# A change to a kernel

A Trainium2 kernel in raw Bass. Each change is traced through the code before it is run; then its result is given, and at the end why.

## The inputs

From the reference program:

~~~python
kernel_name = 'mk_decoder_preln_d2_seqx_r8_7d42bb'
~~~

The reference program's inputs, by name, type and shape:

~~~text
x: float32 [2, 512, 128]
ctx_1024: float32 [2, 77, 128]
L0_attn_Wq: float32 [128, 128]
L0_attn_bq: float32 [128]
L0_attn_Wk: float32 [128, 128]
L0_attn_bk: float32 [128]
L0_attn_Wv: float32 [128, 128]
L0_attn_bv: float32 [128]
L0_attn_Wo: float32 [128, 128]
L0_attn_bo: float32 [128]
L0_attn_sample_idx: int32 [256]
L0_xattn_Wq: float32 [128, 128]
L0_xattn_bq: float32 [128]
L0_xattn_Wk: float32 [128, 128]
L0_xattn_bk: float32 [128]
L0_xattn_Wv: float32 [128, 128]
L0_xattn_bv: float32 [128]
L0_xattn_Wo: float32 [128, 128]
L0_xattn_bo: float32 [128]
L0_ffn_router_weight: float32 [16, 128]
L0_ffn_e_bias: float32 [16]
L0_ffn_gate_w: float32 [16, 64, 128]
L0_ffn_up_w: float32 [16, 64, 128]
L0_ffn_down_w: float32 [16, 128, 64]
L0_ffn_sh_gate_w: float32 [128, 128]
L0_ffn_sh_up_w: float32 [128, 128]
L0_ffn_sh_down_w: float32 [128, 128]
L1_attn_w_r: float32 [128, 128]
L1_attn_w_k: float32 [128, 128]
L1_attn_w_v: float32 [128, 128]
L1_attn_w_g: float32 [128, 128]
L1_attn_w_o: float32 [128, 128]
L1_attn_time_maa_k: float32 [128]
L1_attn_time_maa_v: float32 [128]
L1_attn_time_maa_r: float32 [128]
L1_attn_time_maa_g: float32 [128]
L1_attn_time_decay: float32 [16]
L1_attn_time_faaaa: float32 [16]
L1_attn_ln_g: float32 [128]
L1_attn_ln_b: float32 [128]
L1_xattn_W_q: float32 [128, 128]
L1_xattn_b_q: float32 [128]
L1_xattn_W_k: float32 [128, 128]
L1_xattn_b_k: float32 [128]
L1_xattn_W_v: float32 [128, 128]
L1_xattn_b_v: float32 [128]
L1_xattn_W_o: float32 [128, 128]
L1_xattn_b_o: float32 [128]
L1_ffn_router_w: float32 [4, 128]
L1_ffn_rn_g: float32 [128]
L1_ffn_rn_b: float32 [128]
L1_ffn_w1: float32 [4, 128, 256]
L1_ffn_ln_g: float32 [4, 256]
L1_ffn_ln_b: float32 [4, 256]
L1_ffn_w2: float32 [4, 256, 128]
L1_ffn_on_g: float32 [128]
L1_ffn_on_b: float32 [128]
~~~

## The kernel

This version passes the check below. Parts that the changes do not touch are left out, as marked.

~~~python
from contextlib import ExitStack
import concourse.bass as bass
from concourse import mybir
ALU = mybir.AluOpType
ACT = mybir.ActivationFunctionType
AXX = mybir.AxisListType.X
F32 = mybir.dt.float32
BF16 = mybir.dt.bfloat16
F32R = mybir.dt.float32r
I32 = mybir.dt.int32
U32 = mybir.dt.uint32
P = 128
D = 128
B, S = 2, 512
T = B * S
NT = T // P
CB = S // P
H, HD = 16, 8
# ... lines 19 to 21 left out
G = H // 4
NC = 77
NCP = NC + 1
# ... lines 25 to 27 left out
CW = 103
KP = 3 * CW
E, EG = 16, 4
NM = 9
FE, FH = 4, 256
# ... lines 33 to 35 left out
COLS = ["a_bq", "a_bk", "x0_bq", "x0_bk", "x1_bq", "x1_bk", "maa_k", "maa_v", "maa_r", "maa_g",
        "td", "rn_g", "rn_b", "hn_g", "hn_b"]
COL = {n: i for i, n in enumerate(COLS)}
NCOL = len(COLS) + 16
# ... lines 40 to 44 left out
def build(nc, x, sidx, consts, small, selx, bdx, cols, rows, wa, wb, ctxt, wm, rw, wr, tdrow, urow, w1, w2, rwf, ebias, out):
    with ExitStack() as ctx:
        def sb(name, shape, dt=F32):
            return ctx.enter_context(nc.sbuf_tensor(name, shape, dt))
        made = {}
        def s(name):
            if name not in made:
                made[name] = ctx.enter_context(nc.semaphore(name))
            return made[name]
        ps = ctx.enter_context(nc.psum_tensor("ps", [P, 8, 512], F32))
        cst = sb("cst", [P, 6 * P + 512])
        ident, ones, inv_s = cst[:, 0:P], cst[:, P:2 * P], cst[:, 2 * P:3 * P]
# ... lines 57 to 62 left out
        before4 = sm[:, 52:68].rearrange("p (a b) -> p a b", a=4)
# ... lines 64 to 66 left out
        colsb = sb("colsb", [P, NCOL])
# ... lines 68 to 72 left out
        w1_sb = wm_sb[:, 0:FE * FH]
        w2_sb = wm_sb[:, FE * FH:FE * FH + 8 * P]
# ... lines 75 to 79 left out
        half = sb("half", [P, 256])
# ... lines 81 to 92 left out
        xnT = sb("xnT", [P, B, S + 1])
# ... lines 94 to 96 left out
        big = sb("big", [P, 8192])
        sel_sb = KT[:, 0, :].bitcast(BF16)
        QT = big[:, 7168:8192].rearrange("p (b n) -> p b n", b=B)
        aux = sb("aux", [P, 4096])
        st = sb("st", [P, NT, 6])
        mv = sb("mv", [P, NT, 2])
        veps = sb("veps", [P, NT])
        rstd = sb("rstd", [P, NT])
# ... lines 105 to 110 left out
        Qp_f, Qp = sb2("Qp", [P, G, T])
        bd_f, bd = sb2("bd", [P, 4096])
# ... lines 113 to 126 left out
        Wtab = sb("Wtab", [P, H, P])
# ... lines 128 to 133 left out
        def xnchunk(c):
            return xnT[:, c // CB, 1 + (c % CB) * P:1 + (c % CB + 1) * P]
# ... lines 136 to 178 left out
        V_BANK, SUM_BANK, OUT_BANK = (4, 6), (5, 7), (5, 4)
# ... lines 180 to 186 left out
        den = sb("den", [P, NT])
        comb = bd_f[:, 2560:3584].rearrange("p (c q n) -> p c q n", c=NT, q=4)
        combT = aux[:, 3072:4096].rearrange("p (b n) -> p b n", b=B)
        pairsel = sb("pairsel", [P, 2 * P])
        hs = [Qp_f[:, i // 2, (i % 2) * S:(i % 2 + 1) * S] for i in range(8)] + [bd_f[:, 0:S]] + \
             [big[:, 4096 + i * S:4096 + (i + 1) * S] for i in range(8)] + [bd_f[:, 2048:2048 + S]]
# ... lines 193 to 197 left out
        Rbd = bd_f[:, :].rearrange("p (b j t) -> p b j t", b=B, j=4)
        KTr = Ql_f
        Pr = big[:, 4096:8192].rearrange("p (i h t) -> p i h t", i=2, h=H)
        Rw = aux[:, 0:1024].rearrange("p (b n) -> p b n", b=B)
        Ktm = aux[:, 1024:2048].rearrange("p (c n) -> p c n", c=NT)
        GT = aux[:, 2048:3072].rearrange("p (b n) -> p b n", b=B)
        Vx = big[:, 0:4096].rearrange("p (i h n) -> p i h n", i=2, h=H)
        gv = sb("gv", [P, B, CB * H])
        gn = sb("gn", [P, B, CB * H])
        gy = sb("gy", [P, B, CB * H])
        gx = [attnT[:, 0, :], KT[:, 0, :]]
        yc = aux[:, 3072:4096].rearrange("p (b n) -> p b n", b=B)
        St = sb("St", [P, 2, D])
# ... lines 211 to 236 stand in the diff
                sp.dma_start(x_tm[:, b * CB:(b + 1) * CB, :], x_v[:, b * CB:(b + 1) * CB, :]).then_inc(s(f"x_in{b}"), 16)
                if b == 0:
                    sp.dma_start(cst[:, :], consts).then_inc(s("in_first"), 16)
                    sp.dma_start(sidx_i, sidx).then_inc(s("in_first"), 16)
                    sp.dma_start(sm[:, :], small).then_inc(s("in_first"), 16)
            sp.dma_start(wa_sb[:, :], wa).then_inc(s("in_attn"), 16)
            sp.dma_start(colsb[:, :], cols).then_inc(s("in_attn"), 16)
            sp.dma_start(rowsb[:, :], rows).then_inc(s("in_attn"), 16)
# ... lines 245 to 254 left out
            sp.dma_start(rw_sb[:, E:E + FE], rwf).then_inc(s("in_last"), 16)
            sp.wait_ge(s("x_up"), NT)
            sp.dma_start(sel_sb, selx).then_inc(s("in_sel"), 16)
            for b in range(B):
                sp.wait_ge(s(f"dn_ps{b}"), NM)
            sp.dma_start(w1_sb, w1).then_inc(s("in_late"), 16)
            sp.dma_start(w2_sb, w2).then_inc(s("in_late"), 16)
            for b in range(B):
                sp.wait_ge(s("final"), b + 1)
                sp.dma_start(out_v[:, b * CB:(b + 1) * CB, :], otm[:, b * CB:(b + 1) * CB, :]).then_inc(s("stored"), 16)
# ... lines 265 to 271 left out
        def _(pe):
            mm, tr = nc.tensor.matmul, nc.tensor.transpose
            def keep_warm(n, bank, cols=512):
                for _ in range(n):
                    mm(ps[:, bank, 0:cols], const16[:, 0:P], const16[:, 0:cols], start=True, stop=True)
            def turn_batch(k, b, bank):
                for j in range(CB):
                    pe.wait_ge(s("xn"), NT * k + CB * b + j + 1)
                    i = tr(ps[:, bank, j * P:(j + 1) * P], xn_tm[:, CB * b + j, :], ident)
                i.then_inc(s("xnT_ps"), 1)
# ... lines 282 to 460 left out
            def context(l, k, pairs):
# ... lines 462 to 468 left out
                def natural(b, r):
                    j, u = r // 2, r % 2
                    bank, done = (6, 4)[r % 2] if b else pairs[r % len(pairs)], 16 * l + 8 * b
# ... lines 472 to 482 left out
                    for v in range(2):
                        rows = slice(32 * (2 * u + v), 32 * (2 * u + v) + 32)
# ... lines 485 to 491 left out
                def scores(b, c, g):
                    n, rows, cols = 12 * b + 4 * c + g, slice(32 * g, 32 * g + 32), slice(c * CW, (c + 1) * CW)
# ... lines 494 to 629 left out
            def expand(m):
# ... lines 631 to 636 left out
                rows = slice(32 * q, 32 * q + E)
# ... lines 638 to 703 left out
            def r_scores(c):
# ... lines 705 to 707 left out
                for q in range(4):
                    rows = slice(32 * q, 32 * q + 32)
# ... lines 710 to 744 left out
            def r_spread(b):
                pe.wait_ge(s("r_rs"), b + 1)
                for j in range(CB):
                    i = mm(ps[:, 6 + b, j * P:(j + 1) * P], gx[b][:, j * P:(j + 1) * P],
                           ident, start=True, stop=True)
# ... lines 750 to 757 left out
            for c in range(NT + 1):
                if c < NT:
                    r_scores(c)
                if c == 0:
                    r_project_rows(0)
                    pe.wait_ge(s("r_vt"), 1)
                    turn_batch(3, 1, 7)
# ... lines 765 to 774 left out
                if c == CB + 1:
                    r_mean(0)
                if c == CB + 2:
                    r_variance(0)
# ... lines 779 to 796 stand in the diff
            keep_warm(1, 6)
            natural(0, 3)
            max_transpose(0, 0)
            keep_warm(2, 6)
            turn_batch(4, 1, 5)
            keep_warm(1, 6)
# ... lines 803 to 806 left out
            keep_warm(1, 6)
            natural(0, 6)
            keep_warm(1, 6)
            natural(0, 7)
            max_transpose(0, 2)
            keep_warm(1, 6)
# ... lines 813 to 897 stand in the diff
            def copy_batch(k, b, bank):
                act.wait_ge(s("xnT_ps"), 2 * k + b + 1)
                A(xnT[:, b, 1:S + 1], ps[:, bank, :], ACT.Copy).then_inc(s("xnT"), 1)
            def ln_copy(k):
                for b in range(B):
# ... lines 903 to 905 left out
                    A(xnT[:, b, 1:S + 1], ps[:, 6 + b, :], ACT.Copy).then_inc(s("xnT"), 1)
            ln_copy(0)
            for b in range(B):
                act.wait_ge(s("xsamp_ps"), b + 1)
                A(xsamp[:, b, :], ps[:, b, 0:NS], ACT.Copy).then_inc(s("xsamp"), 1)
            act.wait_ge(s("in_attn"), 16 * 3)
            for b in range(B):
                act.wait_ge(s("ks_ps"), b + 1)
                A(KsT[:, b, :], ps[:, 2 + b, 0:NS], ACT.Identity, bias=col("a_bk")).then_inc(s("ks"), 1)
            for b in range(B):
                act.wait_ge(s("ks"), b + 1)
                A(Ksh[:, b, :], KsT[:, b, :], ACT.Copy).then_inc(s("ksh"), 1)
            for b in range(B):
                act.wait_ge(s("a_q_ps"), b + 1)
                A(QT[:, b, :], ps[:, 4 + b, :], ACT.Identity, bias=col("a_bq")).then_inc(s("a_q"), 1)
                act.wait_ge(s("a_q"), b + 1)
                A(Qh[:, b, :], QT[:, b, :], ACT.Copy).then_inc(s("a_qh"), 1)
# ... lines 923 to 940 left out
            def pre_copies():
                for i, (l, kind) in enumerate(PRE_ORDER):
                    act.wait_ge(s("pre_ps"), i + 1)
                    if kind == "k":
                        act.wait_ge(s("bkm"), 2)
                        src = ps[:, 6, 0:B * NCP].rearrange("p (b n) -> p b n", b=B)[:, :, 0:NC]
# ... lines 947 to 1060 left out
            def r_keys(b):
                act.wait_ge(s("r_pj_ps"), 4 * b + 2)
                A(KTr[:, b, :], ps[:, (5, 7)[b], :], ACT.Copy).then_inc(s("r_kt"), 1)
            def r_values(b):
                act.wait_ge(s("r_pj_ps"), 4 * b + 4)
                A(V_tm[:, CB * b:CB * b + CB, :], ps[:, 7, :].rearrange("p (c d) -> p c d", c=CB),
                  ACT.Copy).then_inc(s("r_vt"), 1)
# ... lines 1068 to 1070 left out
            def r_sum(b):
                act.wait_ge(s("y_ps"), 4 * CB * (b + 1))
                A(yc[:, b, :], ps[:, 6 + b, :], ACT.Copy).then_inc(s("r_y"), 1)
# ... lines 1074 to 1077 left out
            A(rwgb[:, 0:FE], rw_sb[:, E:E + FE], ACT.Copy, scale=col("rn_g")).then_inc(s("rwgb"), 1)
            A(rwgb[:, FE:2 * FE], rw_sb[:, E:E + FE], ACT.Copy, scale=col("rn_b")).then_inc(s("rwgb"), 1)
# ... lines 1080 to 1082 left out
            r_blocks(0, 1)
            r_values(0)
            copy_batch(3, 1, 7)
            r_blocks(1, 0)
# ... lines 1087 to 1131 stand in the diff
            chain = [0]
            def link(ins):
                chain[0] += 1
                ins.then_inc(s("dve_chain"), 1)
                dve.wait_ge(s("dve_chain"), chain[0])
            def ln_stats(k, b):
                cs = range(CB * b, CB * b + CB)
                for c in cs:
                    wait_x(dve, k, c)
                    i = V.bn_stats(st[:, c, :], x_tm[:, c, :])
                link(i)
                for c in cs:
                    i = V.bn_aggr(mv[:, c, :], st[:, c, :])
                link(i)
                V.tensor_scalar(veps[:, CB * b:CB * b + CB], mv[:, CB * b:CB * b + CB, 1], 1e-5, None,
                                ALU.add).then_inc(s("veps"), 1)
            def ln_norm(k, b):
                dve.wait_ge(s("rstd"), 2 * k + b + 1)
                for c in range(CB * b, CB * b + CB):
                    V.tensor_scalar(xn_tm[:, c, :], x_tm[:, c, :], mv[:, c, 0:1], rstd[:, c:c + 1],
                                    ALU.subtract, ALU.mult).then_inc(s("xn"), 1)
            def add_residual(bank, b, sem, ops):
                dve.wait_ge(s(ops), b + 1)
                cs = slice(CB * b, CB * b + CB)
                V.tensor_tensor(x_tm[:, cs, :], ps[:, bank, :].rearrange("p (c d) -> p c d", c=CB), x_tm[:, cs, :],
                                ALU.add).then_inc(s(sem), CB)
# ... lines 1158 to 1265 left out
            def take_max(l, b, r, pairs):
                j, u = r // 2, r % 2
                bank = (6, 4)[r % 2] if b else pairs[r % len(pairs)]
                dve.wait_ge(s("x_s_ps"), 2 * (16 * l + 8 * b + r + 1))
                V.tensor_reduce(mxp[:, b, j, 64 * u:64 * u + 64:HD].rearrange("p (v h) -> p v h", v=2),
                                ps[:, bank:bank + 2, 0:4 * NC].rearrange("p v (h n) -> p v h n", n=NC),
                                AXX, ALU.max).then_inc(s("x_mx"), 1)
            def context(l, xbk, after):
                def normalise(b, halves):
                    dve.wait_ge(s("x_sum"), 24 * l + 12 * b + 12)
                    for h in halves:
                        half_of = slice(h * 256, h * 256 + 256)
                        src, r = ps[:, SUM_BANK[b], half_of], rsx[:, half_of]
                        if l == 0:
                            link(V.tensor_scalar(r, src, 1e-9, None, ALU.add))
                            src = r
                        link(V.reciprocal(r, src))
# ... lines 1283 to 1285 left out
                def add_output(b):
                    dve.wait_ge(s("x_op_ps"), 4 * l + 2 * b + 2)
                    dve.wait_ge(s("xb"), xbk + b + 1)
                    cs = slice(CB * b, CB * b + CB)
                    V.tensor_tensor(x_tm[:, cs, :], ps[:, OUT_BANK[b], :].rearrange("p (c d) -> p c d", c=CB), x_tm[:, cs, :],
# ... lines 1291 to 1296 stand in the diff
                normalise(1, (0,))
                ln_norm(after, 0)
                normalise(1, (1,))
                return add_output
# ... lines 1301 to 1308 left out
            ln_norm(1, 1)
            for r in range(2, 8):
                take_max(0, 0, r, (0, 2))
            add_output = context(0, 2, 2)
            product(0)
            add_output(1)
            ln_stats(2, 1)
# ... lines 1316 to 1340 left out
            def rank_of(vals, cnt, dst, before, t1, t2):
                me = vals.unsqueeze(3).broadcast_to([P, NT, cnt, cnt])
                other = vals.unsqueeze(2).broadcast_to([P, NT, cnt, cnt])
                bm = before.unsqueeze(1).broadcast_to([P, NT, cnt, cnt])
                V.tensor_tensor(t1, other, me, ALU.is_gt)
                link(V.tensor_tensor(t2, other, me, ALU.is_equal))
                link(V.tensor_tensor(t2, t2, bm, ALU.mult))
                link(V.tensor_tensor(t1, t1, t2, ALU.add))
                link(V.reduce_sum(dst, t1, AXX))
            c1 = rt[:, :, 32:48].rearrange("p c (a b) -> p c a b", a=4)
            c2 = rt[:, :, 48:64].rearrange("p c (a b) -> p c a b", a=4)
# ... lines 1352 to 1385 left out
            def add_moe(b):
                dve.wait_ge(s(f"dn_ps{b}"), NM)
                cs = slice(CB * b, CB * b + CB)
# ... lines 1389 to 1425 left out
            def r_scale(b):
# ... lines 1427 to 1431 left out
                wide = [P, CB * H, HD]
# ... lines 1433 to 1441 left out
            for m in range(NT):
# ... lines 1443 to 1445 left out
                for q in range(4):
                    dve.wait_ge(s("r_s_ps"), 4 * m + q + 1)
                    if m >= 2 and q == 0:
                        dve.wait_ge(s("y_ps"), 4 * (m - 1))
                    V.tensor_tensor(Pr[:, m % 2, 4 * q:4 * q + 4, :], ps[:, q, :].rearrange("p (h t) -> p h t", h=4),
                                    Wtab[:, 4 * q:4 * q + 4, :], ALU.mult).then_inc(s("r_p"), 1)
                if m == 0:
                    r_decay_keys(0)
                if j < CB - 1:
# ... lines 1455 to 1464 left out
                    else:
                        dve.wait_ge(s("state"), k)
                        V.scalar_tensor_tensor(out=St[:, k % 2, :], in0=St[:, (k - 1) % 2, :], scalar=w128, in1=Um[:, :],
                                               op0=ALU.mult, op1=ALU.add).then_inc(s("state"), 1)
                if m == 0:
# ... lines 1470 to 1475 stand in the diff
                    r_variance(0)
            def add_recurrence(b):
                dve.wait_ge(s("r_op_ps"), b + 1)
                cs = slice(CB * b, CB * b + CB)
                V.tensor_tensor(x_tm[:, cs, :], ps[:, 4 + b, :].rearrange("p (c d) -> p c d", c=CB), x_tm[:, cs, :],
                                ALU.add).then_inc(s("x_up"), CB)
# ... lines 1482 to 1485 left out
            ln_stats(4, 0)
            r_scale(1)
            ln_norm(4, 0)
            r_gate(1)
            add_recurrence(1)
            ln_stats(4, 1)
            take_max(1, 0, 0, (0, 2))
            take_max(1, 0, 1, (0, 2))
            ln_norm(4, 1)
# ... lines 1495 to 1580 stand in the diff
                link(i)
# ... lines 1582 to 1608 stand in the diff
            Gp = nc.gpsimd
            def inv_std(k):
                for b in range(B):
                    pool.wait_ge(s("veps"), 2 * k + b + 1)
                    sl = slice(CB * b, CB * b + CB)
                    Gp.tensor_tensor(rstd[:, sl], veps[:, sl], half[:, 0:CB], ALU.pow).then_inc(s("rstd"), 1)
            def with_bias(k, name):
                for b in range(B):
                    pool.wait_ge(s("xn"), NT * k + CB * (b + 1))
                    sl = slice(CB * b, CB * b + CB)
                    Gp.tensor_tensor(x_tm[:, sl, :], x_tm[:, sl, :], row(name).unsqueeze(1).broadcast_to([P, CB, D]),
                                     ALU.add).then_inc(s("xb"), 1)
            def repeat_context():
                for b in range(B):
                    Gp.tensor_copy(ctx4[:, b, 0:4 * NC].rearrange("p (h n) -> p h n", h=4),
                                   ctxT[:, b, 0:NC].unsqueeze(1).broadcast_to([P, 4, NC]))
                Gp.memset(ctx4[:, :, 4 * NC:KP], 0.0).then_inc(s("ctxrep"), 1)
            def prepare_blocks():
                Gp.memset(mxp[:, :, :, :], 0.0)
                Gp.memset(indT[:, 4 * NC:KP].bitcast(F32), 0.0)
                Gp.memset(Kbd[:, :, :, 4 * NC:KP], 0.0).then_inc(s("x_init"), 1)
            def value_blocks(l):
                for b in range(B):
                    pool.wait_ge(s("pre"), 3 * l + 2 + b)
                    v = Vst[0:CW, l, b, :, :]
                    Gp.tensor_tensor(v, v, row(f"x{l}_bv")[0:CW].unsqueeze(1).broadcast_to([CW, 3, P]), ALU.add).then_inc(s("vb"), 1)
# ... lines 1635 to 1654 left out
            Gp.tensor_scalar(lamr[:, :], lamr[:, :], 3.0e38, None, ALU.min).then_inc(s("lam_ok"), 1)
            Gp.tensor_scalar(lamc[:, 0:1], lamc[:, 0:1], 3.0e38, None, ALU.min).then_inc(s("lam_ok"), 1)
            pool.wait_ge(s("lam_ok"), 2)
            Gp.tensor_scalar(lamc[:, 1:2], lamc[:, 0:1], -1.0, None, ALU.mult).then_inc(s("lam_ok"), 2)
            Gp.tensor_tensor(Wtab[:, :, :], gapT.unsqueeze(1).broadcast_to([P, H, P]),
                             lamr[:, ::HD].unsqueeze(2).broadcast_to([P, H, P]), ALU.mult).then_inc(s("gap"), 1)
# ... lines 1661 to 1663 left out
            Gp.memset(Vx[:, :, :, :], 0.0).then_inc(s("filled"), 1)
            pool.wait_ge(s("wexp"), 1)
            Gp.tensor_tensor(Wtab[:, :, :], Wtab[:, :, :], causal.unsqueeze(1).broadcast_to([P, H, P]),
                             ALU.mult).then_inc(s("wmask"), 1)
            inv_std(1)
            pool.wait_ge(s("x_mx"), 2)
            with_bias(1, "x0_bo")
            Gp.memset(comb[:, :, :, E:32], 0.0).then_inc(s("filled"), 1)
            inv_std(2)
            inv_std(3)
            pool.wait_ge(s("filled"), 5)
            for c in range(NT):
                pool.wait_ge(s("r_vt"), c // CB + 1)
                if c >= 2:
                    pool.wait_ge(s("y_ps"), 4 * (c - 1))
# ... lines 1679 to 1694 stand in the diff
    import numpy as np
    import ml_dtypes
    import concourse.bacc as bacc
    from concourse.bass_utils import run_bass_kernel_spmd
# ... lines 1699 to 1701 left out
    def every(v):
        return np.broadcast_to(v, (P,) + v.shape)
# ... lines 1704 to 1708 left out
    consts = side([np.eye(P, dtype=f), np.ones((P, P), f), np.full((P, P), 1.0 / S, f), gap, causal, same_head,
                   every(np.arange(S, dtype=f))])
    before4 = (np.arange(4)[None, :] < np.arange(4)[:, None]).astype(f).reshape(-1)
# ... lines 1712 to 1723 left out
        for part in range(3):
# ... lines 1725 to 1732 left out
    rows = every(np.concatenate([a[A0 + "bv"], a[A0 + "bo"], a[X0 + "bv"], a[X0 + "bo"], a[X1 + "b_v"], a[X1 + "b_o"],
# ... lines 1734 to 1757 left out
~~~

## The check

Each version is built for the chip and then run in the instruction-level simulator with its race detector on. The run must end, and the outputs must be finite and agree with the reference within bounds. A version can fail by a data race, a semaphore race, a deadlock, NaN or inf, wrong values, a read of memory that it has not written, or a refusal by the build. The simulator fills memory that was never written with NaN and refuses most reads of bytes that still belong to an earlier tile.

## Change 1, to the kernel above

~~~diff
--- before.py
+++ after.py
@@ -211,26 +211,30 @@
         Um = sb("Um", [P, D])
         w128 = lamc[:, 2:3]
         sq = xn_tm[:, :, :].rearrange("p (b c) d -> p b (c d)", b=B)
-        hn = [t.rearrange("p (c n) -> p c n", n=FE * FH) for t in
-              (big[:, 0:4096], Wtab[:, :, :].rearrange("p h n -> p (h n)"),
-               Qp_f[:, :, :].rearrange("p g t -> p (g t)")[:, 0:2 * FE * FH])]
-        hn = [hn[0][:, c, :] for c in range(CB)] + [hn[1 + c // 2][:, c % 2, :] for c in range(CB)]
-        hidT = big[:, 4096:8192].rearrange("p (k n) -> p k n", k=8)
-        otm = aux[:, 1024:2048].rearrange("p (c n) -> p c n", c=NT)
-        HB = (0, 2, 6)
-        def F_DONE(n):
-            return 3 * min(n, CB) + 4 * max(n - CB, 0)
+        spread = Qp_f[:, :, :].rearrange("p g t -> p (g t)")
+        gain_diag, w1T, gram = spread[:, 0:1024], spread[:, 1024:2048], spread[:, 2048:2560]
+        shift_rows = spread[:, 2560:2816]
+        shift_cols = spread[:, 2816:3072].rearrange("p (v n) -> p v n", v=2)
+        gains = spread[:, 3072:4096]
+        first_row = pairsel[:, 0:P]
+        quad_form = Wtab[:, :, :].rearrange("p h n -> p (h n)").rearrange("p (e n) -> p e n", e=FE)
+        xs = big[:, 0:4096].rearrange("p (b e n) -> p b e n", b=B, e=FE)
+        hidT = [big[:, 4096:8192].rearrange("p (k n) -> p k n", k=8), aux[:, :].rearrange("p (k n) -> p k n", k=8)]
+        factor = bd_f[:, 0:1024].rearrange("p (b c n) -> p b c n", b=B, c=CB)
+        factorT = bd_f[:, 1024:2048].rearrange("p (b n) -> p b n", b=B)
+        otm = bd_f[:, 2048:3072].rearrange("p (c n) -> p c n", c=NT)
+        ranks = bd_f[:, 3072:3328].rearrange("p (b i c m n) -> p b i c m n", b=B, i=2, c=CB, m=FE)
+        wmean = sb("wmean", [P, FE])
+        ROUTE_BANK, FACTOR_BANK, DOWN_BANK = (5, 6), (7, 4), (5, 6)
         fsm = sb("fsm", [P, NT, FE])
         fw = sb("fw", [P, NT, FE])
+        frk = sb("frk", [P, NT, FE])
         f1 = sb("f1", [P, NT])
         f2 = sb("f2", [P, NT])
         lg = sb("lg", [P, NT, FE])
         rwgb = sb("rwgb", [P, 2 * FE])
-        fst = sb("fst", [P, FE, 6])
-        fmv = sb("fmv", [P, NT, FE, 2])
         fve = sb("fve", [P, NT, FE])
         frs = sb("frs", [P, NT, FE])
-        fnm = sb("fnm", [P, NT, FE])
         @block.sync
         def _(sp):
             for b in range(B):
@@ -779,18 +783,48 @@
                 if c == CB + 3:
                     r_spread(0)
             query, natural, max_transpose, both_batches, output_half = context(1, 4, (0, 2))
+            def w1_turns():
+                pe.wait_ge(s("fw_act"), 4)
+                for q in range(8):
+                    i = tr(ps[:, q // 4, (q % 4) * P:(q % 4 + 1) * P], w1_sb[:, q * P:(q + 1) * P], ident)
+                    if q % 4 == 3:
+                        i.then_inc(s("fw_ps"), 1)
+            def w1_gram():
+                pe.wait_ge(s("fw_act"), 6)
+                for e in range(FE):
+                    for v in range(2):
+                        part = w1T[:, (2 * e + v) * P:(2 * e + v + 1) * P]
+                        i = mm(ps[:, 0, e * P:(e + 1) * P], part, part, start=(v == 0), stop=(v == 1))
+                i.then_inc(s("fw_ps"), 1)
+            def w1_shifts():
+                pe.wait_ge(s("f_pre"), 3)
+                for v in range(2):
+                    i = mm(ps[:, 1, v * P:(v + 1) * P], shift_cols[:, v, :], ident, start=True, stop=True)
+                i.then_inc(s("fw_ps"), 1)
+            def w1_gains():
+                pe.wait_ge(s("f_pre"), 1)
+                for q in range(8):
+                    i = mm(ps[:, 2 + q // 4, (q % 4) * P:(q % 4 + 1) * P], ones, gain_diag[:, q * P:(q + 1) * P],
+                           start=True, stop=True)
+                    if q % 4 == 3:
+                        i.then_inc(s("fw_ps"), 1)
             r_mean(1)
+            w1_turns()
             r_output(0)
-            keep_warm(3, 2)
             r_variance(1)
-            keep_warm(14, 2)
+            keep_warm(9, 2)
+            w1_gram()
+            w1_shifts()
             r_spread(1)
+            w1_gains()
             turn_batch(4, 0, 6)
-            keep_warm(3, 2)
+            pe.wait_ge(s("fw_act"), 8)
+            keep_warm(3, 1)
             query(0, 6)
             r_output(1)
-            keep_warm(2, 2)
+            pe.wait_ge(s("fw_act"), 7)
             natural(0, 0)
+            pe.wait_ge(s("fw_act"), 10)
             natural(0, 1)
             keep_warm(8, 6)
             natural(0, 2)
@@ -813,85 +847,100 @@
             max_transpose(0, 3)
             keep_warm(4, 6)
             both_batches()
-            def f_hidden(c):
-                pe.wait_ge(s("xnT"), 2 * 5 + c // CB + 1)
-                if c >= 3:
-                    pe.wait_ge(s("f_hn"), F_DONE(c - 2))
-                    pe.wait_ge(s("f_hv"), min(c - 2, CB))
-                for v in range(2):
-                    i = mm(ps[:, HB[c % 3] + v, :], xnchunk(c), w1_sb[:, v * 512:(v + 1) * 512], start=True, stop=True)
-                i.then_inc(s("f_h_ps"), 1)
-            def f_turn(b, qs):
-                pe.wait_ge(s("f_hn"), F_DONE(CB * (b + 1)))
-                pe.wait_ge(s("f_hv"), CB)
-                if b == 1:
-                    pe.wait_ge(s("f_cmb"), CB)
-                for q in qs:
-                    r = 8 * b + q
-                    if r == 0:
-                        pe.wait_ge(s("fsub"), 1)
-                    if r >= 2:
-                        pe.wait_ge(s("f_hT"), r - 1)
+            def f_route(b):
+                pe.wait_ge(s("rwgb"), 2)
+                pe.wait_ge(s("xnT"), 2 * 5 + b + 1)
+                for j in range(CB):
+                    mm(ps[:, ROUTE_BANK[b], j * FE:(j + 1) * FE], xnchunk(CB * b + j), rwgb[:, 0:FE], start=True, stop=True)
+                mm(ps[:, ROUTE_BANK[b], CB * FE:(CB + 1) * FE], ones, rwgb[:, FE:2 * FE], start=True,
+                   stop=True).then_inc(s("f_rt_ps"), 1)
+            def f_quad(b, es):
+                pe.wait_ge(s("xnT"), 2 * 5 + b + 1)
+                for e in es:
+                    if b == 0:
+                        pe.wait_ge(s("x_exp"), 24 * 2)
+                    else:
+                        pe.wait_ge(s("f_z"), e + 1)
+                    mm(ps[:, e, :], gram[:, e * P:(e + 1) * P], xnT[:, b, 1:S + 1], start=True, stop=True).then_inc(s("f_y_ps"), 1)
+            def f_variance(b):
+                for e in range(FE):
+                    pe.wait_ge(s("f_z"), FE * b + e + 1)
                     for j in range(CB):
-                        i = tr(ps[:, 4 + r % 2, j * P:(j + 1) * P], hn[CB * b + j][:, q * P:(q + 1) * P], ident)
-                    i.then_inc(s("f_hT_ps"), 1)
-            def f_down(c):
-                pe.wait_ge(s("f_hT"), 8)
-                if c >= 2:
-                    pe.wait_ge(s("f_cmb"), c - 1)
+                        i = mm(ps[:, ROUTE_BANK[b], 32 + FE * j + e:33 + FE * j + e], quad_form[:, e, j * P:(j + 1) * P],
+                               ones[:, 0:1], start=True, stop=True)
+                i.then_inc(s("f_rt_ps"), 1)
+            def f_factor(b):
+                pe.wait_ge(s("f_c"), b + 1)
+                for j in range(CB):
+                    i = tr(ps[:, FACTOR_BANK[b], j * P:(j + 1) * P], factor[:, b, j, :], ident)
+                i.then_inc(s("f_ct_ps"), 1)
+            def f_columns(b, es):
+                pe.wait_ge(s("f_pre"), 4 + FE)
+                pe.wait_ge(s("f_ct"), b + 1)
+                for e in es:
+                    rows = slice(32 * e, 32 * e + 32)
+                    if b == 0:
+                        bank = e
+                        pe.wait_ge(s("f_z"), FE + e + 1)
+                    else:
+                        bank = (4, 7)[e % 2]
+                        if e >= 2:
+                            pe.wait_ge(s("f_xs"), FE + e - 1)
+                    mm(ps[:, bank, :], first_row[rows, :], factorT[rows, b, :], start=True, stop=True).then_inc(s("f_bc_ps"), 1)
+            def f_hidden(b, v):
+                n = 2 * b + v
                 for e in range(FE):
-                    for v in range(2):
-                        i = mm(ps[:, 4 + c % 2, e * P:(e + 1) * P], hidT[:, 2 * e + v, c * P:(c + 1) * P],
-                               w2_sb[:, (2 * e + v) * P:(2 * e + v + 1) * P], start=(v == 0), stop=(v == 1))
-                i.then_inc(s("f_o_ps"), 1)
-            def f_expert(e):
-                pe.wait_ge(s("f_hT"), 8 + 2 * e + 2)
-                for j in range(CB):
-                    for v in range(2):
-                        i = mm(ps[:, e, j * P:(j + 1) * P], hidT[:, 2 * e + v, j * P:(j + 1) * P],
-                               w2_sb[:, (2 * e + v) * P:(2 * e + v + 1) * P], start=(v == 0), stop=(v == 1))
-                i.then_inc(s("f_oe_ps"), 1)
+                    pe.wait_ge(s("f_xs"), FE * b + e + 1)
+                    if n:
+                        pe.wait_ge(s("f_hT"), FE * (n - 1) + e + 1)
+                    q = 2 * e + v
+                    mm(ps[:, e, :], w1_sb[:, q * P:(q + 1) * P], xs[:, b, e, :], start=True, stop=False)
+                for e in range(FE):
+                    rows = slice(32 * e, 32 * e + 32)
+                    mm(ps[:, e, :], shift_rows[rows, v * P:(v + 1) * P], factorT[rows, b, :], start=False,
+                       stop=True).then_inc(s("f_hT_ps"), 1)
+            def f_down(b, v):
+                for e in range(FE):
+                    pe.wait_ge(s("f_hT"), FE * (2 * b + v) + e + 1)
+                    q = 2 * e + v
+                    for j in range(CB):
+                        i = mm(ps[:, DOWN_BANK[b], j * P:(j + 1) * P], hidT[b][:, q, j * P:(j + 1) * P], w2_sb[:, q * P:(q + 1) * P],
+                               start=(v == 0 and e == 0 and j == 0), stop=(v == 1 and e == FE - 1), skip_group_check=True)
+                if v == 1:
+                    i.then_inc(s("f_o_ps"), 1)
             keep_warm(10, 2)
             output_half(1, 0)
             turn_batch(5, 0, 3)
             keep_warm(3, 2)
             pe.wait_ge(s("in_late"), 16 * 2)
-            f_hidden(0)
+            f_quad(0, (0, 1))
             output_half(1, 1)
-            f_hidden(1)
-            f_hidden(2)
-            keep_warm(3, 5)
-            turn_batch(5, 1, 5)
-            keep_warm(3, 4)
-            pe.wait_ge(s("rwgb"), 2)
-            pe.wait_ge(s("xnT"), 2 * 5 + 2)
-            for c in range(NT):
-                mm(ps[:, 4, c * FE:(c + 1) * FE], xnchunk(c), rwgb[:, 0:FE], start=True, stop=True)
-            mm(ps[:, 4, NT * FE:(NT + 1) * FE], ones, rwgb[:, FE:2 * FE], start=True, stop=True).then_inc(s("fl_ps"), 1)
-            keep_warm(4, 5)
-            f_hidden(3)
-            keep_warm(6, 5)
-            f_hidden(4)
-            keep_warm(7, 5)
-            f_turn(0, range(2))
-            f_hidden(5)
-            f_turn(0, range(2, 4))
-            f_hidden(6)
-            f_turn(0, range(4, 8))
-            f_down(0)
-            f_down(1)
-            f_hidden(7)
-            f_down(2)
-            f_down(3)
-            pe.wait_ge(s("f_hn"), F_DONE(6))
-            keep_warm(10, 6)
-            f_turn(1, range(4))
-            f_expert(0)
-            f_turn(1, range(4, 6))
-            f_expert(1)
-            f_turn(1, range(6, 8))
-            f_expert(2)
-            f_expert(3)
+            f_route(0)
+            f_quad(0, (2, 3))
+            f_variance(0)
+            keep_warm(8, 7)
+            turn_batch(5, 1, 4)
+            keep_warm(4, 7)
+            f_quad(1, range(FE))
+            f_route(1)
+            keep_warm(10, 7)
+            f_factor(0)
+            f_variance(1)
+            f_columns(0, range(FE))
+            pe.wait_ge(s("f_ct"), 1)
+            keep_warm(6, 7)
+            pe.wait_ge(s("fw_dve"), 2)
+            f_hidden(0, 0)
+            f_down(0, 0)
+            f_hidden(0, 1)
+            f_factor(1)
+            f_columns(1, (0, 1))
+            f_down(0, 1)
+            f_columns(1, (2, 3))
+            f_hidden(1, 0)
+            f_down(1, 0)
+            f_hidden(1, 1)
+            f_down(1, 1)
         @block.scalar
         def _(act):
             A = nc.scalar.activation
@@ -1087,45 +1136,55 @@
             r_keys(1)
             r_blocks(1, 1)
             r_values(1)
+            for e in range(FE):
+                act.wait_ge(s("fw_dve"), 1)
+                part = w1_sb[:, e * FH:(e + 1) * FH]
+                A(part, part, ACT.Identity, bias=wmean[:, e:e + 1]).then_inc(s("fw_act"), 1)
             r_sum(0)
             r_deviation(0)
             r_gates(0)
             r_gates(1)
             r_sum(1)
+            for v in range(2):
+                act.wait_ge(s("fw_ps"), v + 1)
+                A(w1T[:, v * S:(v + 1) * S], ps[:, v, :], ACT.Copy).then_inc(s("fw_act"), 1)
             r_deviation(1)
             A(spare[:, :], half[:, 0:1], ACT.Exp)
+            act.wait_ge(s("fw_ps"), 3)
+            A(gram, ps[:, 0, :], ACT.Copy, scale=1.0 / FH).then_inc(s("fw_act"), 1)
+            act.wait_ge(s("fw_ps"), 4)
+            A(shift_rows, ps[:, 1, 0:FH], ACT.Copy).then_inc(s("fw_act"), 1)
+            for v in range(2):
+                act.wait_ge(s("fw_ps"), v + 5)
+                A(gains[:, v * S:(v + 1) * S], ps[:, 2 + v, :], ACT.Copy).then_inc(s("fw_act"), 1)
             copy_batch(4, 0, 6)
             query_copy(1, 0, 6)
             copy_batch(4, 1, 5)
             query_copy(1, 1, 5)
             context(1)
             copy_batch(5, 0, 3)
-            copy_batch(5, 1, 5)
-            def f_norm(c):
-                act.wait_ge(s("f_st"), c + 1)
-                for e in range(FE - 1 if c < CB else FE):
-                    if e == 2 and c < CB:
-                        act.wait_ge(s("f_hv"), c + 1)
-                    A(hn[c][:, e * FH:(e + 1) * FH], ps[:, HB[c % 3] + e // 2, (e % 2) * FH:(e % 2 + 1) * FH],
-                      ACT.Identity, scale=frs[:, c, e:e + 1], bias=fnm[:, c, e:e + 1]).then_inc(s("f_hn"), 1)
-            def f_relu(b, q):
-                act.wait_ge(s("f_hT_ps"), 8 * b + q + 1)
-                if b == 1 and q == 0:
-                    act.wait_ge(s("f_o_ps"), CB)
-                A(hidT[:, q, :], ps[:, 4 + (8 * b + q) % 2, :], ACT.Relu, scale=colsb[:, len(COLS) + q:len(COLS) + q + 1],
-                  bias=colsb[:, len(COLS) + 8 + q:len(COLS) + 9 + q]).then_inc(s("f_hT"), 1)
-            f_norm(0)
-            f_norm(1)
-            act.wait_ge(s("fsub"), 1)
-            A(fsm[:, :, :], fsm[:, :, :], ACT.Exp).then_inc(s("fexp"), 1)
-            f_norm(2)
-            f_norm(3)
-            for q in range(8):
-                f_relu(0, q)
-            for c in range(CB, NT):
-                f_norm(c)
-            for q in range(8):
-                f_relu(1, q)
+            copy_batch(5, 1, 4)
+            def f_exp(b):
+                act.wait_ge(s("fsub"), b + 1)
+                cs = slice(CB * b, CB * b + CB)
+                A(fsm[:, cs, :], fsm[:, cs, :], ACT.Exp).then_inc(s("fexp"), 1)
+            def f_factor(b):
+                act.wait_ge(s("f_ct_ps"), b + 1)
+                A(factorT[:, b, :], ps[:, FACTOR_BANK[b], :], ACT.Copy).then_inc(s("f_ct"), 1)
+            def f_relu(b, v, es):
+                for e in es:
+                    act.wait_ge(s("f_hT_ps"), FE * (2 * b + v) + e + 1)
+                    A(hidT[b][:, 2 * e + v, :], ps[:, e, :], ACT.Relu).then_inc(s("f_hT"), 1)
+            f_exp(0)
+            f_factor(0)
+            f_relu(0, 0, range(2))
+            f_exp(1)
+            f_relu(0, 0, range(2, 4))
+            f_relu(0, 1, range(2))
+            f_factor(1)
+            f_relu(0, 1, range(2, 4))
+            f_relu(1, 0, range(4))
+            f_relu(1, 1, range(4))
         @block.vector
         def _(dve):
             V = nc.vector
@@ -1291,6 +1350,10 @@
                                     ALU.add).then_inc(s("x_up"), CB)
                 for r in range(8):
                     take_max(l, 1, r, ())
+                if l == 1:
+                    dve.wait_ge(s("fw_act"), 10)
+                    dve.wait_ge(s("fw_ps"), 2)
+                    V.tensor_tensor(w1_sb, w1_sb, gains, ALU.mult).then_inc(s("fw_dve"), 1)
                 normalise(0, (0, 1))
                 add_output(0)
                 ln_stats(after, 0)
@@ -1470,6 +1533,10 @@
                     r_decay_queries(1)
                 if m == 1:
                     r_decay_keys(1)
+                if m == CB - 1:
+                    dve.wait_ge(s("in_late"), 16 * 2)
+                    link(V.reduce_sum(wmean[:, :], w1_sb.rearrange("p (e n) -> p e n", e=FE), AXX))
+                    V.tensor_scalar(wmean[:, :], wmean[:, :], -1.0 / FH, None, ALU.mult).then_inc(s("fw_dve"), 1)
                 if m == CB + 1:
                     r_centre(0)
                 if m == CB + 2:
@@ -1495,86 +1562,65 @@
             for r in range(2, 8):
                 take_max(1, 0, r, (0, 2))
             add_output = context(1, 4, 5)
-            add_output(1)
-            ln_stats(5, 1)
-            def f_stats(c):
-                dve.wait_ge(s("f_h_ps"), c + 1)
+            def f_second(b):
+                cs = slice(CB * b, CB * b + CB)
+                link(V.tensor_tensor(f2[:, cs], rstd[:, cs], rstd[:, cs], ALU.mult))
+                link(V.tensor_tensor(f2[:, cs], f2[:, cs], mv[:, cs, 1], ALU.mult))
+                V.tensor_scalar(f2[:, cs], f2[:, cs], 1e-5, None, ALU.add).then_inc(s("f_sq"), 1)
+            def f_form(b, es):
+                for e in es:
+                    dve.wait_ge(s("f_y_ps"), FE * b + e + 1)
+                    if b:
+                        dve.wait_ge(s("f_rt_ps"), 2)
+                    V.tensor_tensor(quad_form[:, e, :], xnT[:, b, 1:S + 1], ps[:, e, :], ALU.mult).then_inc(s("f_z"), 1)
+            def f_variance(b):
+                dve.wait_ge(s("f_rt_ps"), 2 * b + 2)
+                V.tensor_scalar(fve[:, CB * b:CB * b + CB, :], ps[:, ROUTE_BANK[b], 32:32 + CB * FE].rearrange("p (c e) -> p c e", e=FE),
+                                1e-5, None, ALU.add).then_inc(s("f_sq"), 1)
+            def f_route(b):
+                cs, wide = slice(CB * b, CB * b + CB), [P, CB, FE]
+                deep = [P, CB, FE, FE]
+                bank = ps[:, ROUTE_BANK[b], :]
+                dve.wait_ge(s("f_rt_ps"), 2 * b + 1)
+                dve.wait_ge(s("f_pow"), 2 * b + 1)
+                link(V.tensor_tensor(lg[:, cs, :], bank[:, 0:CB * FE].rearrange("p (c e) -> p c e", e=FE),
+                                     f2[:, cs].unsqueeze(2).broadcast_to(wide), ALU.mult))
+                link(V.tensor_tensor(lg[:, cs, :], lg[:, cs, :], bank[:, CB * FE:(CB + 1) * FE].unsqueeze(1).broadcast_to(wide),
+                                     ALU.add))
+                link(V.tensor_reduce(f1[:, cs], lg[:, cs, :], AXX, ALU.max))
+                V.tensor_tensor(fsm[:, cs, :], lg[:, cs, :], f1[:, cs].unsqueeze(2).broadcast_to(wide),
+                                ALU.subtract).then_inc(s("fsub"), 1)
+                me, other = lg[:, cs, :].unsqueeze(3).broadcast_to(deep), lg[:, cs, :].unsqueeze(2).broadcast_to(deep)
+                above, level = ranks[:, b, 0, :, :, :], ranks[:, b, 1, :, :, :]
+                V.tensor_tensor(above, other, me, ALU.is_gt)
+                link(V.tensor_tensor(level, other, me, ALU.is_equal))
+                link(V.tensor_tensor(level, level, before4.unsqueeze(1).broadcast_to(deep), ALU.mult))
+                link(V.tensor_tensor(above, above, level, ALU.add))
+                link(V.reduce_sum(frk[:, cs, :], above, AXX))
+            def f_weigh(b):
+                cs, wide = slice(CB * b, CB * b + CB), [P, CB, FE]
+                dve.wait_ge(s("fexp"), b + 1)
+                V.reduce_sum(f1[:, cs], fsm[:, cs, :], AXX)
+                link(V.scalar_tensor_tensor(out=fw[:, cs, :], in0=frk[:, cs, :], scalar=1.5, in1=fsm[:, cs, :],
+                                            op0=ALU.is_lt, op1=ALU.mult))
+                link(V.reduce_sum(den[:, cs], fw[:, cs, :], AXX))
+                link(V.scalar_tensor_tensor(out=den[:, cs], in0=f1[:, cs], scalar=1e-8, in1=den[:, cs], op0=ALU.mult, op1=ALU.add))
+                link(V.reciprocal(den[:, cs], den[:, cs]))
+                dve.wait_ge(s("f_pre"), 5 + FE)
+                link(V.tensor_tensor(factor[:, b, :, 1::32], fw[:, cs, :], den[:, cs].unsqueeze(2).broadcast_to(wide), ALU.mult))
+                dve.wait_ge(s("f_pow"), 2 * b + 2)
+                V.tensor_tensor(factor[:, b, :, 0::32], factor[:, b, :, 1::32], frs[:, cs, :], ALU.mult).then_inc(s("f_c"), 1)
+            def f_scale(b):
                 for e in range(FE):
-                    i = V.bn_stats(fst[:, e, :], ps[:, HB[c % 3] + e // 2, (e % 2) * FH:(e % 2 + 1) * FH])
-                link(i)
-                for e in range(FE):
-                    i = V.bn_aggr(fmv[:, c, e, :], fst[:, e, :])
-                link(i)
-                V.tensor_scalar(fve[:, c, :], fmv[:, c, :, 1], 1e-5, None, ALU.add).then_inc(s("f_ve"), 1)
-            def f_shift(c):
-                dve.wait_ge(s("f_rs"), c + 1)
-                V.scalar_tensor_tensor(out=fnm[:, c, :], in0=fmv[:, c, :, 0], scalar=-1.0, in1=frs[:, c, :],
-                                       op0=ALU.mult, op1=ALU.mult).then_inc(s("f_st"), 1)
-                if c >= CB:
-                    return
-                e = FE - 1
-                V.tensor_scalar(hn[c][:, e * FH:(e + 1) * FH], ps[:, HB[c % 3] + 1, FH:2 * FH], fmv[:, c, e, 0:1],
-                                frs[:, c, e:e + 1], ALU.subtract, ALU.mult).then_inc(s("f_hv"), 1)
-            def f_combine(c):
-                dve.wait_ge(s("f_o_ps"), c + 1)
-                bank = ps[:, 4 + c % 2, :]
-                link(V.tensor_scalar(otm[:, c, :], bank[:, 0:P], fw[:, c, 0:1], None, ALU.mult))
-                for e in range(1, FE):
-                    i = V.scalar_tensor_tensor(out=otm[:, c, :], in0=bank[:, e * P:(e + 1) * P], scalar=fw[:, c, e:e + 1],
-                                               in1=otm[:, c, :], op0=ALU.mult, op1=ALU.add)
-                    if e < FE - 1:
-                        link(i)
-                i.then_inc(s("f_cmb"), 1)
-            f_stats(0)
-            ln_norm(5, 1)
-            f_stats(1)
-            f_shift(0)
-            link(V.tensor_tensor(f2[:, :], rstd[:, :], rstd[:, :], ALU.mult))
-            link(V.tensor_tensor(f2[:, :], f2[:, :], mv[:, :, 1], ALU.mult))
-            V.tensor_scalar(f2[:, :], f2[:, :], 1e-5, None, ALU.add).then_inc(s("f_v2"), 1)
-            f_stats(2)
-            f_shift(1)
-            f_shift(2)
-            dve.wait_ge(s("fl_ps"), 1)
-            dve.wait_ge(s("f_r2"), 1)
-            raw = ps[:, 4, 0:NT * FE].rearrange("p (c e) -> p c e", e=FE)
-            link(V.tensor_tensor(lg[:, :, :], raw, f2[:, :].unsqueeze(2).broadcast_to([P, NT, FE]), ALU.mult))
-            link(V.tensor_tensor(lg[:, :, :], lg[:, :, :], ps[:, 4, NT * FE:(NT + 1) * FE].unsqueeze(1).broadcast_to([P, NT, FE]),
-                                 ALU.add))
-            link(V.tensor_reduce(f1[:, :], lg[:, :, :], AXX, ALU.max))
-            V.tensor_tensor(fsm[:, :, :], lg[:, :, :], f1[:, :].unsqueeze(2).broadcast_to([P, NT, FE]),
-                            ALU.subtract).then_inc(s("fsub"), 1)
-            f_stats(3)
-            f_shift(3)
-            f_stats(4)
-            dve.wait_ge(s("fexp"), 1)
-            link(V.reduce_sum(f1[:, :], fsm[:, :, :], AXX))
-            link(V.reciprocal(f1[:, :], f1[:, :]))
-            link(V.tensor_tensor(fsm[:, :, :], fsm[:, :, :], f1[:, :].unsqueeze(2).broadcast_to([P, NT, FE]), ALU.mult))
-            f_shift(4)
-            rank_of(fsm[:, :, :], FE, fw[:, :, :], before4, c1, c2)
-            f_stats(5)
-            link(V.tensor_scalar(fw[:, :, :], fw[:, :, :], 1.5, None, ALU.is_lt))
-            link(V.tensor_tensor(fw[:, :, :], fw[:, :, :], fsm[:, :, :], ALU.mult))
-            link(V.reduce_sum(f1[:, :], fw[:, :, :], AXX))
-            link(V.tensor_scalar(f1[:, :], f1[:, :], 1e-8, None, ALU.add))
-            f_shift(5)
-            link(V.reciprocal(f1[:, :], f1[:, :]))
-            link(V.tensor_tensor(fw[:, :, :], fw[:, :, :], f1[:, :].unsqueeze(2).broadcast_to([P, NT, FE]), ALU.mult))
-            f_stats(6)
-            f_combine(0)
-            f_shift(6)
-            f_combine(1)
-            f_stats(7)
-            f_combine(2)
-            f_shift(7)
-            f_combine(3)
+                    dve.wait_ge(s("f_bc_ps"), FE * b + e + 1)
+                    V.tensor_tensor(xs[:, b, e, :], xnT[:, b, 1:S + 1], ps[:, (4, 7)[e % 2] if b else e, :],
+                                    ALU.mult).then_inc(s("f_xs"), 1)
             def last_layernorm(b):
                 cs = range(CB * b, CB * b + CB)
                 sl = slice(CB * b, CB * b + CB)
-                dve.wait_ge(s("f_cmb"), CB * (b + 1))
+                dve.wait_ge(s("f_o_ps"), b + 1)
                 for c in cs:
-                    i = V.bn_stats(st[:, c, :], otm[:, c, :])
+                    i = V.bn_stats(st[:, c, :], ps[:, DOWN_BANK[b], (c % CB) * P:(c % CB + 1) * P])
                 link(i)
                 for c in cs:
                     i = V.bn_aggr(mv[:, c, :], st[:, c, :])
@@ -1582,27 +1628,29 @@
                 V.tensor_scalar(veps[:, sl], mv[:, sl, 1], 1e-5, None, ALU.add).then_inc(s("veps"), 1)
                 dve.wait_ge(s("rstd"), 2 * 6 + b + 1)
                 for c in cs:
-                    i = V.tensor_scalar(otm[:, c, :], otm[:, c, :], mv[:, c, 0:1], rstd[:, c:c + 1], ALU.subtract, ALU.mult)
+                    i = V.tensor_scalar(otm[:, c, :], ps[:, DOWN_BANK[b], (c % CB) * P:(c % CB + 1) * P], mv[:, c, 0:1],
+                                        rstd[:, c:c + 1], ALU.subtract, ALU.mult)
                 link(i)
                 link(V.tensor_tensor(otm[:, sl, :], otm[:, sl, :], row("on_g").unsqueeze(1).broadcast_to([P, CB, D]), ALU.mult))
                 dve.wait_ge(s("xb"), 6 + b + 1)
                 V.tensor_tensor(otm[:, sl, :], otm[:, sl, :], x_tm[:, sl, :], ALU.add).then_inc(s("final"), 1)
-            def combine_expert(e):
-                dve.wait_ge(s("f_oe_ps"), e + 1)
-                for j in range(CB):
-                    c, src = CB + j, ps[:, e, j * P:(j + 1) * P]
-                    if e == 0:
-                        i = V.tensor_scalar(otm[:, c, :], src, fw[:, c, 0:1], None, ALU.mult)
-                    else:
-                        i = V.scalar_tensor_tensor(out=otm[:, c, :], in0=src, scalar=fw[:, c, e:e + 1], in1=otm[:, c, :],
-                                                   op0=ALU.mult, op1=ALU.add)
-                if e < FE - 1:
-                    link(i)
-                else:
-                    i.then_inc(s("f_cmb"), CB)
+            f_second(0)
+            f_form(0, (0, 1))
+            add_output(1)
+            ln_stats(5, 1)
+            f_form(0, (2, 3))
+            ln_norm(5, 1)
+            f_route(0)
+            f_variance(0)
+            f_second(1)
+            f_weigh(0)
+            f_form(1, range(FE))
+            f_scale(0)
+            f_variance(1)
+            f_route(1)
+            f_weigh(1)
+            f_scale(1)
             last_layernorm(0)
-            for e in range(FE):
-                combine_expert(e)
             last_layernorm(1)
         @block.gpsimd
         def _(pool):
@@ -1679,16 +1727,40 @@
                 o = 2048 * (c % 2)
                 Gp.tensor_copy(big[:, o:o + H * (P + HD)].rearrange("p (h n) -> p h n", h=H)[:, :, 0:HD],
                                V_tm[:, c, :].rearrange("p (h d) -> p h d", h=H)).then_inc(s("vx"), 1)
+                if c == 1:
+                    pool.wait_ge(s("dn_ps1"), NM)
+                    Gp.tensor_tensor(gain_diag.rearrange("p (q n) -> p q n", q=8), ident.unsqueeze(1).broadcast_to([P, 8, P]),
+                                     colsb[:, len(COLS):len(COLS) + 8].unsqueeze(2).broadcast_to([P, 8, P]),
+                                     ALU.mult).then_inc(s("f_pre"), 1)
+                    Gp.memset(shift_cols, 0.0).then_inc(s("f_pre"), 1)
+                    pool.wait_ge(s("f_pre"), 2)
+                    for v in range(2):
+                        i = Gp.tensor_copy(shift_cols[:, v, 1::32], colsb[:, len(COLS) + 8 + v:len(COLS) + 16:2])
+                    i.then_inc(s("f_pre"), 1)
+                    pool.wait_ge(s("w_ps"), 16)
+                    Gp.memset(first_row, 0.0).then_inc(s("f_pre"), 1)
+                    pool.wait_ge(s("f_pre"), 4)
+                    for e in range(FE):
+                        Gp.memset(first_row[32 * e:32 * e + 1, :], 1.0).then_inc(s("f_pre"), 1)
+                    pool.wait_ge(s("f_pre"), 4 + FE)
             inv_std(4)
             pool.wait_ge(s("x_mx"), 16 + 2)
             with_bias(4, "x1_bo")
-            inv_std(5)
-            for c in range(NT):
-                if c == 1:
-                    pool.wait_ge(s("f_v2"), 1)
-                    Gp.tensor_tensor(f2[:, :], f2[:, :], half[:, 0:NT], ALU.pow).then_inc(s("f_r2"), 1)
-                pool.wait_ge(s("f_ve"), c + 1)
-                Gp.tensor_tensor(frs[:, c, :], fve[:, c, :], half[:, 0:FE], ALU.pow).then_inc(s("f_rs"), 1)
+            pool.wait_ge(s("r_s_ps"), 4 * NT)
+            Gp.memset(bd_f[:, 0:1024], 0.0).then_inc(s("f_pre"), 1)
+            def f_power(out, base, n, sem, got):
+                pool.wait_ge(s(got[0]), got[1])
+                Gp.tensor_tensor(out, base, half[:, 0:n] if n == CB else half[:, 0:n].rearrange("p (c e) -> p c e", e=FE),
+                                 ALU.pow).then_inc(s(sem), 1)
+            pool.wait_ge(s("veps"), 2 * 5 + 1)
+            Gp.tensor_tensor(rstd[:, 0:CB], veps[:, 0:CB], half[:, 0:CB], ALU.pow).then_inc(s("rstd"), 1)
+            f_power(f2[:, 0:CB], f2[:, 0:CB], CB, "f_pow", ("f_sq", 1))
+            pool.wait_ge(s("veps"), 2 * 5 + 2)
+            Gp.tensor_tensor(rstd[:, CB:NT], veps[:, CB:NT], half[:, 0:CB], ALU.pow).then_inc(s("rstd"), 1)
+            f_power(frs[:, 0:CB, :], fve[:, 0:CB, :], CB * FE, "f_pow", ("f_sq", 2))
+            f_power(f2[:, CB:NT], f2[:, CB:NT], CB, "f_pow", ("f_sq", 3))
+            f_power(frs[:, CB:NT, :], fve[:, CB:NT, :], CB * FE, "f_pow", ("f_sq", 4))
+            pool.wait_ge(s("f_xs"), FE * B)
             with_bias(5, "on_b")
             inv_std(6)
 def kernel(**inputs):
~~~

### Trace

1. The diff, in order.
- Aliases: `spread` in Qp_f (gain_diag 0:1024, w1T 1024:2048, gram 2048:2560, shift_rows, shift_cols, gains 3072:4096); quad_form in Wtab; xs in big 0:4096; hidT in big 4096:8192 and aux; factor, factorT, otm and ranks in bd_f 0:3328; first_row in pairsel. New wmean and frk; fst, fmv and fnm go.
- PE preparation: w1_turns (banks 0, 1), w1_gram (0), w1_shifts (1), w1_gains (2, 3); semaphores fw_ps, fw_act, f_pre.
- PE tail: f_route and f_variance (banks 5, 6), f_quad (0 to 3), f_factor (7, 4), f_columns, f_hidden, f_down (5, 6).
- ACT: centring of w1, evacuations, copy_batch(5,1,4), exp, factorT, relu.
- DVE: wmean at m == 3, gains product, forms, routing, scaling, final norm from PSUM.
- Pool: f_pre constants at c == 1, bd_f memset, powers, a wait on f_xs.

2. Does the preparation chain count correctly? DVE at m == 3 waits `in_late` 32 and raises fw_dve to 1. ACT centres four experts, fw_act 1 to 4. PE turns wait 4 and raise fw_ps to 1 and 2. ACT copies w1T, fw_act 5 and 6. Gram waits 6 and raises fw_ps to 3; shifts raise it to 4; gains to 5 and 6. ACT waits 3, 4, 5, 6 in that order and reaches fw_act 10. Bank 0 is rewritten by gram and bank 1 by shifts only after fw_act 6, so both w1T reads are finished. `keep_warm(3, 1)` waits 8, natural(0,0) on banks 0 and 1 waits 7, natural(0,1) on banks 2 and 3 waits 10. Each reuse is covered.

3. Can that chain deadlock? SP issues w1 and w2 after dn_ps, before the recurrence needs them. ACT's w1T copies sit after r_sum(1) and before r_deviation(1). PE issues r_mean(1), then the turns, then r_variance(1), and gram waits only on copies ACT reaches before r_deviation. No cycle among printed lines. Which banks r_mean uses is left out.

4. Is w1 scaled too early? The gains product waits fw_act 10 and fw_ps 2, so the transposes have read w1_sb. f_hidden follows `fw_dve` 2. Gram comes from centred, unscaled w1, as a variance before gain needs.

5. f_pre: gain_diag 1, zero 2, strided copies 3, first_row zero 4, four ones 5 to 8, bd_f zero 9. Gains wait 1, shifts 3, columns 8, f_weigh 9. `shift_cols[:, v, 1::32]` has four elements and `8 + v : 16 : 2` has four. Pool writes Qp_f after dn_ps1 and reads colsb, which that chain already used on ACT. The pairsel overwrite waits w_ps 16; expand is left out. The bd_f memset waits r_s_ps 32, all eight chunks of r_scores, the readers of Rbd.

6. f_sq and f_pow. DVE raises f_sq in the order second(0), variance(0), second(1), variance(1). Pool's powers wait 1, 2, 3, 4 in that order. Between them Pool waits veps 12, which ln_stats(5,1) supplies before f_route(0). f_route waits f_pow 1 and 3, f_weigh 2 and 4. These agree.

7. Banks 0 to 3 in the tail. f_quad(0) waits x_exp 48 and xnT 11; the latter also finishes the copy from bank 3. f_quad(1,e) waits f_z e+1. f_columns(0,e) waits f_z 5 to 8. f_hidden(0,0) waits f_xs 1 to 4, and the later passes wait f_hT 4(n-1)+e+1, ending at 13 to 16 reached by the final relu. f_form(1) waits f_rt_ps 2 before overwriting quad_form.

8. Banks 4 and 7. turn_batch(5,1,4) needs xn after add_output(1) has read bank 4. f_factor(1) follows xnT 12. f_columns(1) waits f_ct 2; e = 2 waits f_xs 5 and e = 3 waits 6. keep_warm(6,7) follows f_ct 1. keep_warm(8,7) follows f_z 4, so after normalise(1).

9. Bank 5: does anything order `f_route(0)` on DVE against PE's `f_variance(0)`? PE raises f_rt_ps to 1 after the logits in columns 0:20, then writes columns 32:48 once f_z arrives. DVE issues f_form(0,(2,3)), ln_norm(5,1), then f_route(0), which waits only f_rt_ps 1 and f_pow 1. Neither implies f_rt_ps 2. DVE may read columns 0:20 while PE still writes 32:48. The bytes never meet, so no value is raced; but the Trainium skill's PSUM page says that a TensorE write and a VectorE read of one bank and quadrant in the same cycle collide even at disjoint columns. This stays open. In batch 1, DVE's f_variance(1) waits 4 before f_route(1), so bank 6 is free of it.

10. Bank 5 and bank 6 reuse by f_down: it follows f_xs 1 and 5, after every DVE routing read. Only the first matmul has start=True; the PSUM page says that clears the bank's bits, so the other columns first overwrite and then add. Nothing else writes bank 5 between f_down(0,0) and f_down(0,1). skip_group_check is given.

11. Deadlock in the tail. ACT f_exp(1) waits fsub 2; DVE reaches it after f_scale(0) and variance(1). PE issues variance(1) and columns(0) without needing the later relus. f_factor(1) waits f_c 2, and DVE f_weigh(1) needs fexp 2, already past. f_columns(1,(2,3)) waits on f_scale(1) of e = 0 and 1, whose columns were issued earlier. Everything ends.

12. Values. factorT row 32e carries weight times rstd and row 32e+1 the weight. first_row picks the former; shift_rows adds shift times weight. Weights are non-negative, so relu commutes with them. The denominator `f1 * 1e-8 + den` equals the normalised form with 1e-8. Ranking logits replaces ranking softmax values, the same order. quad_form times ones gives the variance, gram being scaled by 1/256.

13. Operands: DVE instructions take at most one PSUM input; Pool takes none; row tiles in f_columns and f_hidden go to separate banks.

14. Weighing. Counts, lifetimes and arithmetic close. The riskiest access is the same-bank pair in step 9: its byte ranges, 0:20 and 32:48, are disjoint, while the f_rt_ps 1 wait does order the bytes that are read. If the check judges whole banks, it is a data race; judged by bytes, it is clean. The forecast leans narrowly to a pass, with B as the alternative.

Verdict before the run: it passes the check (chance of passing: 56 in 100).

### Result

The version failed with a data race.

~~~text
PsumBankConflict: PSUM bank conflict (core 0): DVE READ(ps) and the earlier PE WRITE(ps) both use PSUM bank 5, partitions 0-31, and nothing orders them: the earlier instruction is PE instruction #1160 and engine DVE is only synchronized with PE instructions through #1148.
Prior Instruction I-1836 :  PE Matmult out=[dt.float32@ps_set+2606:[[4096, 128], [1, 1]]] in=[dt.float32@cst_set+128:[[1280, 128], [1, 1]], dt.float32@Wtab_set+1408:[[2048, 128], [1, 128]]] start_tensor_calc=True stop_tensor_calc=True tile_size=(128, 128) tile_position=(0, 0) 
Current Instruction I-3599 : DVE TensorTensor wait:S[f_pow]>=1 out=[dt.float32@lg_set:[[32, 128], [1, 16]]] in=[dt.float32@ps_set+2560:[[4096, 128], [1, 16]], dt.float32@f2_set:[[8, 128], [1, 4], [0, 4]]] op=AluOpType.mult  update:S[dve_chain]++1
~~~

## Trying a fix

Step 9 found this. PE instruction #1160 writes 2606 = 2560 + 46, bank 5 column 46 of `f_variance(0)` (e = 2, j = 3); the DVE instruction is the first product of `f_route(0)`, reading columns 0:16. PE #1148 is too early; `f_rt_ps` 2 must be awaited.

~~~diff
--- before.py
+++ after.py
@@ -1582,5 +1582,5 @@
                 deep = [P, CB, FE, FE]
                 bank = ps[:, ROUTE_BANK[b], :]
-                dve.wait_ge(s("f_rt_ps"), 2 * b + 1)
+                dve.wait_ge(s("f_rt_ps"), 2 * b + 2)
                 dve.wait_ge(s("f_pow"), 2 * b + 1)
                 link(V.tensor_tensor(lg[:, cs, :], bank[:, 0:CB * FE].rearrange("p (c e) -> p c e", e=FE),
~~~

Count 2 comes with the last variance matmul, so both routing reads of bank 5 follow it. That matmul needs only `f_z` 4, raised before `f_route(0)`, hence no cycle. Batch 1 already waits 4 in `f_variance(1)`. The later reuse by `f_down` follows `f_xs`. What remains is a second fault in the long tail, such as a lifetime in `bd_f`, `aux` or `big` that rests on left-out lines. Chance of passing: 77 in 100.

The patched version passed the check.

The run confirms that waiting for the variance matmuls cures the conflict and shows no second fault; the patched version was not run on a chip. `f_route(0)` no longer overlaps PE's `f_variance(0)`; sharing bank 5 requires that the reads of the one be ordered against the writes of the other. Batch 1 gains no new order. "`f_rt_ps` 2 must be awaited" is too strict: holding PE's `f_variance(0)` until `fsub` 1 would also order the pair, as the kernel before the change held `f_turn`. That variant was not run.

## Why change 1 failed

The deciding rule is the Trainium skill's, on its PSUM page: accesses by two engines are guarded per bank and quadrant, not per address. An overlapping pair on a chip raises `PSUM_COLLISION` and can return wrong data (not run).

Before the change all logits lay in bank 4 and were read after `fl_ps` 1. PE's next write there, in `f_turn(0, range(2))`, waited for `fsub` 1, which DVE raised after its reads.

The trace in hindsight. Step 9 found the exact pair and cited the rule that disjoint columns still collide, and then left the matter open.

Step 14 is where the judgement failed. It treated "judged by bytes" as a live possibility and leaned to a pass. That assumed, without support, a checker looser than the rule just cited.

The printed code settled it: `ROUTE_BANK[b]` stands in both the logits and the variance lines, the DVE order is `f_route(0)` then `f_variance(0)`, and of these two only the latter waits `2 * b + 2`. Step 9 was right about batch 1, where `f_variance(1)` comes first on DVE and its wait for `f_rt_ps` 4 covers bank 6. Step 7 has a slip that does not bear on the result: the `f_hT` waits of `f_hidden` end at 9 to 12, and 13 to 16 are those of `f_down(1, 1)`. Step 13 is too wide in saying that the row tiles of `f_columns` go to separate banks. In batch 1, e = 0 and 2 share bank 4, and e = 1 and 3 share bank 7; the waits for `f_xs` 5 and 6 keep them apart in time.

To carry over. When a change puts two TensorE results in different columns of one PSUM bank and quadrant, check that another engine's access to the first is ordered against the writes of the second. Either side may come first, or the results may go to different banks.
